# A change to a kernel

A Trainium2 kernel in raw Bass. Each change is traced through the code before it is run; then its result is given, and at the end why.

## The inputs

The reference program's inputs, by name, type and shape:

~~~text
r_dense_x: float32 [2048, 128]
ids: int32 [2048, 26]
tbl_0: float32 [1250, 128]
tbl_1: float32 [125000, 128]
tbl_2: float32 [1000, 128]
tbl_3: float32 [1000, 128]
tbl_4: float32 [12500, 128]
tbl_5: float32 [1250, 128]
tbl_6: float32 [12500, 128]
tbl_7: float32 [12500, 128]
tbl_8: float32 [1250, 128]
tbl_9: float32 [1250, 128]
tbl_10: float32 [12500, 128]
tbl_11: float32 [12500, 128]
tbl_12: float32 [1250, 128]
tbl_13: float32 [12500, 128]
tbl_14: float32 [1000, 128]
tbl_15: float32 [1000, 128]
tbl_16: float32 [12500, 128]
tbl_17: float32 [1000, 128]
tbl_18: float32 [12500, 128]
tbl_19: float32 [1250, 128]
tbl_20: float32 [1250, 128]
tbl_21: float32 [1250, 128]
tbl_22: float32 [1000, 128]
tbl_23: float32 [1000, 128]
tbl_24: float32 [1250, 128]
tbl_25: float32 [1000, 128]
W_top1: float32 [479, 512]
b_top1: float32 [512]
W_top2: float32 [512, 256]
b_top2: float32 [256]
W_top3: float32 [256, 1]
~~~

## The kernel

This version passes the check below.

~~~python
from contextlib import ExitStack
import numpy as np
import concourse.bass as bass
from concourse import mybir
F32 = mybir.dt.float32
F32R = mybir.dt.float32r
I32 = mybir.dt.int32
ALU = mybir.AluOpType
ACT = mybir.ActivationFunctionType
P = 128
D = 128
TABLES = 26
F = TABLES + 1
HID1, HID2 = 512, 256
HALF = 2 * P
TILES, HALVES = 16, 8
VROWS = 125
CHUNKS = [8] * 8 + [10] * 2
KEPT = len(CHUNKS)
CHUNK_AT = [sum(CHUNKS[:n]) for n in range(KEPT + 1)]
UNIT = 2
UNITS = CHUNK_AT[KEPT] // UNIT
HOTS = 10
PAIRS = KEPT // 2
IDS = 3
SIZES = sorted(set(CHUNKS))
ROW_NO_AT = {n: sum(SIZES[:i]) for i, n in enumerate(SIZES)}
GATHERED = TABLES - KEPT
GROUPS = [range(f, min(f + 4, GATHERED)) for f in range(0, GATHERED, 4)]
TURNS = len(GROUPS)
FEATS = 2
FPAD = 32
BATCH = 8
BATCHES = 4
WIDTH = 3
RECTS = [(3, 5), (6, 8), (9, 11), (12, 14), (15, 18), (18, 20), (21, 24), (24, 26), (1, 2)]
RECT_AT = [sum(x[1] for x in RECTS[:n]) for n in range(len(RECTS))]
ZP_CHUNKS = 4
PACK = 16 * len(RECTS)
OUTS = 7
def feat_turns():
    order = [("tile", 0, n) for n in range(TURNS)] + [("pair", 0, 0), ("pair", 0, 1)]
    for n in range(TURNS):
        order += [("tile", 1, n)]
        if n + 2 < PAIRS:
            order += [("pair", 0, n + 2)]
    order += [("pair", 1, 0), ("pair", 1, 1)]
    for t in range(2, TILES):
        h = t // 2
        if t % 2 == 0:
            order += [("tile", t, 0), ("pair", h, 2), ("tile", t, 1), ("pair", h, 3), ("tile", t, 2),
                      ("tile", t, 3), ("pair", h, 4)]
        else:
            order += [("tile", t, n) for n in range(TURNS)]
            if h + 1 < HALVES:
                order += [("pair", h + 1, 0), ("pair", h + 1, 1)]
    return {x: n for n, x in enumerate(order)}
def units_before(h, n):
    return UNITS * h + CHUNK_AT[n] // UNIT
FEAT_AT = feat_turns()
def bass_dlrm_tower(nc, dense_t, ids_gathered, ids_kept, gathered, kept, w1, b1, w2, b2, w3, out):
    with ExitStack() as ctx:
        def sb(name, shape, dt=F32):
            return ctx.enter_context(nc.sbuf_tensor(name, shape, dt))
        def lo(name, shape):
            at = (nc.sbuf_base + 31) // 32 * 32
            part = ctx.enter_context(nc.sbuf_tensor(name, shape, F32R, align_bytes=32))
            return part, nc.alloc_sbuf_tensor_at(f"{name}_before", shape, F32, offset=at)
        def pb(name, shape):
            return ctx.enter_context(nc.psum_tensor(name, shape, F32))
        def sem(name):
            return ctx.enter_context(nc.semaphore(name))
        ident = sb("ident", [P, P])
        row_int, row_no = sb("row_int", [P, sum(SIZES)], I32), sb("row_no", [P, sum(SIZES)])
        table_hi = sb("table_hi", [VROWS, CHUNK_AT[KEPT], D], F32R)
        table_lo, table = lo("table_lo", [VROWS, CHUNK_AT[KEPT], D])
        ids_now = sb("ids_now", [P, TILES, GATHERED], I32)
        rows = sb("rows", [P, GATHERED, D])
        ids_row = sb("ids_row", [P, IDS, 2, HALF], I32)
        hot = sb("hot", [P, HOTS, UNIT, HALF], F32R)
        dense = sb("dense", [P, HALF])
        feat = [sb(f"feat{i}", [P, P * FPAD]) for i in range(FEATS)]
        stage = sb("stage", [P, KEPT, P])
        z = sb("z", [P, TABLES, P])
        zp = [sb(f"zp{i}", [P, ZP_CHUNKS, HALF]) for i in range(2)]
        w1_sb = sb("w1_sb", [P, ZP_CHUNKS, HID1])
        w2_sb = sb("w2_sb", [P, HID1 // P, HID2])
        w3_sb = sb("w3_sb", [P, HID2 // P])
        b1_sb = sb("b1_sb", [P, HID1 // P])
        b2_sb = sb("b2_sb", [P, HID2 // P])
        hid1 = sb("hid1", [P, HID1 // P, HALF])
        hid2 = sb("hid2", [P, HID2 // P, HALF])
        y = sb("y", [1, HALF])
        ps_feat = [pb(f"ps_feat{i}", [P, 512]) for i in range(2)]
        ps_gram = [pb(f"ps_gram{i}", [P, BATCH, P]) for i in range(2)]
        ps_mlp = [pb(f"ps_mlp{i}", [P, 512]) for i in range(2)]
        constants_set = sem("constants_set")
        ident_ready = sem("ident_ready")
        row_no_ready = sem("row_no_ready")
        pads_ready = sem("pads_ready")
        weights_landed = sem("weights_landed")
        biases_landed = sem("biases_landed")
        table_landed = [sem(f"table_landed{n}") for n in range(KEPT)]
        hi_ready, lo_ready = sem("hi_ready"), sem("lo_ready")
        ids_landed = sem("ids_landed")
        rows_landed = [sem(f"rows_landed{n}") for n in range(TURNS)]
        ids_row_landed = [sem(f"ids_row_landed{i}") for i in range(IDS)]
        dense_landed, dense_put = sem("dense_landed"), sem("dense_put")
        hot_built, hot_free = sem("hot_built"), sem("hot_free")
        turned, emptied = sem("turned"), sem("emptied")
        unstaged = sem("unstaged")
        gram_done = sem("gram_done")
        z_by_act, z_by_dve = sem("z_by_act"), sem("z_by_dve")
        packed = [sem(f"packed{i}") for i in range(4)]
        packed_dense = [sem(f"packed_dense{i}") for i in range(2)]
        mlp_done, mlp_copied = sem("mlp_done"), sem("mlp_copied")
        y_written = sem("y_written")
        block = ctx.enter_context(nc.Block())
        def feature(t, first, stop):
            return feat[t % FEATS][:].rearrange("d (c j f) -> d f j c", j=4, f=FPAD)[:, first:stop, :, :]
        def by_group(x):
            return x.rearrange("d f (j c) -> d f j c", j=4)
        @block.sync
        def _(sp):
            def load_ids_row(h, p):
                at = PAIRS * h + p
                if at >= IDS:
                    sp.wait_ge(hot_built, units_before((at - IDS) // PAIRS, 2 * ((at - IDS) % PAIRS) + 2))
                sp.dma_start(ids_row[:, at % IDS, :, :],
                             ids_kept[2 * p:2 * p + 2, h * HALF:(h + 1) * HALF].partition_broadcast(P)
                             ).then_inc(ids_row_landed[at % IDS], 16)
            def load_table(n):
                sp.dma_start(table[:, CHUNK_AT[n]:CHUNK_AT[n + 1], :].rearrange("p c d -> p (c d)"),
                             kept[n].rearrange("(p c) d -> p (c d)", c=CHUNKS[n])).then_inc(table_landed[n], 16)
            def load_dense(h):
                if h > 0:
                    sp.wait_ge(dense_put, 2 * h)
                sp.dma_start(dense[:], dense_t[:, h * HALF:(h + 1) * HALF]).then_inc(dense_landed, 16)
            def pack(t):
                h = t // 2
                if t % 2 == 0:
                    if h >= 2:
                        sp.wait_ge(mlp_done, OUTS * (h - 2) + HID1 // P)
                    sp.dma_start(zp[h % 2][:, ZP_CHUNKS - 1, :], dense_t[:, h * HALF:(h + 1) * HALF]
                                 ).then_inc(packed_dense[h % 2], 16)
                sp.wait_ge(z_by_act, BATCHES * (t + 1))
                sp.wait_ge(z_by_dve, BATCHES * (t + 1))
                q = 32 * (t % 4)
                for (g, height), at in zip(RECTS, RECT_AT):
                    sp.dma_start(zp[h % 2][at:at + height, 0:WIDTH, P * (t % 2):P * (t % 2 + 1)],
                                 z[q:q + height, g - 1:g - 1 + WIDTH, :]).then_inc(packed[t % 4], 16)
            sp.dma_start(ids_now[:].rearrange("p t f -> p (t f)"), ids_gathered).then_inc(ids_landed, 16)
            for p in range(PAIRS):
                load_ids_row(0, p)
                load_table(2 * p)
                load_table(2 * p + 1)
            load_dense(0)
            sp.dma_start(w1_sb[:], w1).then_inc(weights_landed, 16)
            sp.dma_start(w2_sb[:], w2.rearrange("(k p) m -> p k m", p=P)).then_inc(weights_landed, 16)
            sp.dma_start(w3_sb[:], w3).then_inc(biases_landed, 16)
            sp.dma_start(b1_sb[:], b1).then_inc(biases_landed, 16)
            sp.dma_start(b2_sb[:], b2).then_inc(biases_landed, 16)
            for t in range(TILES + 2):
                h = t // 2
                if t % 2 == 0 and 0 < h < HALVES:
                    load_ids_row(h, 4)
                if t >= 2:
                    pack(t - 2)
                if t % 2 == 0 and h + 1 < HALVES:
                    load_ids_row(h + 1, 0)
                if t % 2 == 1 and h + 1 < HALVES:
                    for p in range(1, 4):
                        load_ids_row(h + 1, p)
                    load_dense(h + 1)
        @block.gpsimd
        def _(pool):
            for n in SIZES:
                nc.gpsimd.iota(row_int[:, ROW_NO_AT[n]:ROW_NO_AT[n] + n], [[1, n]], base=0, channel_multiplier=n
                               ).then_inc(row_no_ready, 1)
            pool.wait_ge(constants_set, 1)
            nc.gpsimd.affine_select(out=ident[:], in_=ident[:], compare_op=ALU.not_equal, fill=1.0, base=0,
                                    pattern=[[-1, P]], channel_multiplier=1).then_inc(ident_ready, 1)
            pool.wait_ge(ids_landed, 16)
            for t in range(TILES):
                for n, group in enumerate(GROUPS):
                    if t >= 1:
                        pool.wait_ge(turned, TURNS * (t - 1) + n + 1)
                    for f in group:
                        nc.gpsimd.indirect_dma_start(
                            rows[:, f, :], None, gathered[f],
                            bass.IndirectOffsetOnAxis(ap=ids_now[:, t, f:f + 1], axis=0),
                        ).then_inc(rows_landed[n], 16)
        @block.tensor
        def _(pe):
            def bank_free(at):
                if at >= 2:
                    pe.wait_ge(emptied, at - 1)
            def turn(t, n):
                if t >= TILES:
                    return
                at = FEAT_AT["tile", t, n]
                pe.wait_ge(rows_landed[n], 16 * len(GROUPS[n]) * (t + 1))
                bank_free(at)
                for k, f in enumerate(GROUPS[n]):
                    mm = nc.tensor.transpose(ps_feat[at % 2][:, k * P:(k + 1) * P], rows[:, f, :], ident[:])
                mm.then_inc(turned, 1)
            def look_up(h, p):
                if h >= HALVES:
                    return
                at = FEAT_AT["pair", h, p]
                bank_free(at)
                for k in range(2):
                    n = 2 * p + k
                    if h == 0:
                        pe.wait_ge(lo_ready, n + 1)
                    for i in range(CHUNKS[n] // UNIT):
                        u = units_before(h, n) + i
                        pe.wait_ge(hot_built, u + 1)
                        for c in range(UNIT):
                            ch = UNIT * i + c
                            for part in (table_hi, table_lo):
                                mm = nc.tensor.matmul(ps_feat[at % 2][:, k * HALF:(k + 1) * HALF],
                                                      part[:, CHUNK_AT[n] + ch, :], hot[0:VROWS, u % HOTS, c, :],
                                                      start=(ch == 0 and part is table_hi),
                                                      stop=(ch == CHUNKS[n] - 1 and part is table_lo))
                        mm.then_inc(hot_free, 1)
            def products(t, b):
                if t < 0 or t >= TILES:
                    return
                x = feat[t % FEATS]
                if b == 0:
                    pe.wait_ge(emptied, max(FEAT_AT["tile", t, TURNS - 1], FEAT_AT["pair", t // 2, PAIRS - 1]) + 1)
                    pe.wait_ge(dense_put, t + 1)
                    if t % 2 == 1:
                        pe.wait_ge(unstaged, t // 2 + 1)
                    if t < FEATS:
                        pe.wait_ge(pads_ready, FEATS)
                at = BATCHES * t + b
                if at >= 2:
                    pe.wait_ge(z_by_act, at - 1)
                    pe.wait_ge(z_by_dve, at - 1)
                for c in range(BATCH):
                    four = x[:, P * (BATCH * b + c):P * (BATCH * b + c + 1)]
                    mm = nc.tensor.matmul(ps_gram[at % 2][:, c, 0:4 * F], four,
                                          four.rearrange("d (j f) -> d j f", f=FPAD)[:, :, 0:F], start=True, stop=True)
                mm.then_inc(gram_done, 1)
            def layer1(h, n):
                if h < 0:
                    return
                at = OUTS * h + n
                if n == 0:
                    for t in (2 * h, 2 * h + 1):
                        pe.wait_ge(packed[t % 4], PACK * (t // 4 + 1))
                    pe.wait_ge(packed_dense[h % 2], 16 * (h // 2 + 1))
                    if h == 0:
                        pe.wait_ge(weights_landed, 16 * 2)
                if at >= 2:
                    pe.wait_ge(mlp_copied, at - 1)
                for c in range(ZP_CHUNKS):
                    mm = nc.tensor.matmul(ps_mlp[at % 2][:, 0:HALF], w1_sb[:, c, n * P:(n + 1) * P], zp[h % 2][:, c, :],
                                          start=(c == 0), stop=(c == ZP_CHUNKS - 1))
                mm.then_inc(mlp_done, 1)
            def layer2(h, n):
                if h < 0:
                    return
                at = OUTS * h + HID1 // P + n
                pe.wait_ge(mlp_copied, at - 1)
                for c in range(HID1 // P):
                    if n == 0:
                        pe.wait_ge(mlp_copied, OUTS * h + c + 1)
                    mm = nc.tensor.matmul(ps_mlp[at % 2][:, 0:HALF], w2_sb[:, c, n * P:(n + 1) * P], hid1[:, c, :],
                                          start=(c == 0), stop=(c == HID1 // P - 1))
                mm.then_inc(mlp_done, 1)
            def layer3(h):
                if h < 0:
                    return
                if h == 0:
                    pe.wait_ge(biases_landed, 16 * 3)
                at = OUTS * h + OUTS - 1
                pe.wait_ge(mlp_copied, at)
                for c in range(HID2 // P):
                    mm = nc.tensor.matmul(ps_mlp[at % 2][0:1, 0:HALF], w3_sb[:, c:c + 1], hid2[:, c, :],
                                          start=(c == 0), stop=(c == HID2 // P - 1))
                mm.then_inc(mlp_done, 1)
            def even(t):
                h = t // 2
                turn(t, 0)
                products(t - 1, 0)
                look_up(h, 2)
                turn(t, 1)
                products(t - 1, 1)
                look_up(h, 3)
                turn(t, 2)
                layer2(h - 3, 0)
                products(t - 1, 2)
                layer2(h - 3, 1)
                turn(t, 3)
                look_up(h, 4)
                products(t - 1, 3)
                layer3(h - 3)
            def odd(t):
                h = t // 2
                for b in range(BATCHES):
                    turn(t, b)
                    products(t - 1, b)
                    layer1(h - 2, b)
                look_up(h + 1, 0)
                look_up(h + 1, 1)
            pe.wait_ge(ident_ready, 1)
            for n in range(TURNS):
                turn(0, n)
            look_up(0, 0)
            look_up(0, 1)
            for n in range(TURNS):
                turn(1, n)
                if n + 2 < PAIRS:
                    look_up(0, n + 2)
            for b in range(BATCHES):
                products(0, b)
            look_up(1, 0)
            look_up(1, 1)
            for t in range(2, TILES, 2):
                even(t)
                odd(t + 1)
            late = HALVES - 3
            products(TILES - 1, 0)
            layer2(late, 0)
            products(TILES - 1, 1)
            layer2(late, 1)
            products(TILES - 1, 2)
            layer3(late)
            products(TILES - 1, 3)
            for h in (late + 1, late + 2):
                for n in range(HID1 // P):
                    layer1(h, n)
                layer2(h, 0)
                layer2(h, 1)
                layer3(h)
        def copy_products(eng, copy, js, done, t, b):
            if t < 0 or t >= TILES:
                return
            at = BATCHES * t + b
            eng.wait_ge(gram_done, at + 1)
            if t >= 4 and b == 0:
                eng.wait_ge(packed[t % 4], PACK * (t // 4))
            q = 32 * (t % 4)
            for j in js:
                op = copy(z[q:q + 32, :, 32 * j + BATCH * b:32 * j + BATCH * (b + 1)],
                          ps_gram[at % 2][32 * j:32 * (j + 1), :, F * j + 1:F * (j + 1)].rearrange("p c g -> p g c"))
            op.then_inc(done, 1)
        @block.scalar
        def _(act):
            copy = nc.scalar.copy
            def empty_turn(t, n):
                if t >= TILES:
                    return
                at = FEAT_AT["tile", t, n]
                act.wait_ge(turned, TURNS * t + n + 1)
                if t >= FEATS and n == 0:
                    act.wait_ge(gram_done, BATCHES * (t - FEATS + 1))
                group = GROUPS[n]
                copy(feature(t, group.start, group.stop),
                     by_group(ps_feat[at % 2][:, 0:P * len(group)].rearrange("d (f s) -> d f s", s=P))
                     ).then_inc(emptied, 1)
            def empty_pair(h, p):
                if h >= HALVES:
                    return
                at = FEAT_AT["pair", h, p]
                act.wait_ge(hot_free, units_before(h, 2 * p + 2))
                two = ps_feat[at % 2][:].rearrange("d (f s) -> d f s", s=HALF)
                if p == 0 and h >= 1:
                    act.wait_ge(gram_done, BATCHES * (2 * h - 1))
                copy(feature(2 * h, GATHERED + 2 * p, GATHERED + 2 * p + 2), by_group(two[:, :, 0:P]))
                if p == 0 and h >= 1:
                    act.wait_ge(unstaged, h)
                copy(stage[:, 2 * p:2 * p + 2, :], two[:, :, P:HALF]).then_inc(emptied, 1)
            def take(t, b):
                copy_products(act, copy, (2, 3), z_by_act, t, b)
            def result1(h, n):
                if h < 0:
                    return
                at = OUTS * h + n
                if n == 0 and h == 0:
                    act.wait_ge(biases_landed, 16 * 3)
                act.wait_ge(mlp_done, at + 1)
                nc.scalar.activation(hid1[:, n, :], ps_mlp[at % 2][:, 0:HALF], ACT.Relu,
                                     bias=b1_sb[:, n:n + 1]).then_inc(mlp_copied, 1)
            def result2(h, n):
                if h < 0:
                    return
                at = OUTS * h + HID1 // P + n
                act.wait_ge(mlp_done, at + 1)
                nc.scalar.activation(hid2[:, n, :], ps_mlp[at % 2][:, 0:HALF], ACT.Relu,
                                     bias=b2_sb[:, n:n + 1]).then_inc(mlp_copied, 1)
            def store_y(h):
                if h < 0:
                    return
                at = OUTS * h + OUTS - 1
                act.wait_ge(mlp_done, at + 1)
                if h > 0:
                    act.wait_ge(y_written, 16 * h)
                copy(y[:], ps_mlp[at % 2][0:1, 0:HALF]).then_inc(mlp_copied, 1)
                act.wait_ge(mlp_copied, at + 1)
                act.dma_start(out[h * HALF:(h + 1) * HALF, :].rearrange("b o -> o b"), y[:]).then_inc(y_written, 16)
            def even(t):
                h = t // 2
                empty_turn(t, 0)
                take(t - 1, 0)
                empty_pair(h, 2)
                empty_turn(t, 1)
                take(t - 1, 1)
                empty_pair(h, 3)
                empty_turn(t, 2)
                result2(h - 3, 0)
                take(t - 1, 2)
                result2(h - 3, 1)
                empty_turn(t, 3)
                empty_pair(h, 4)
                take(t - 1, 3)
                store_y(h - 3)
            def odd(t):
                h = t // 2
                for b in range(BATCHES):
                    empty_turn(t, b)
                    take(t - 1, b)
                    result1(h - 2, b)
                empty_pair(h + 1, 0)
                empty_pair(h + 1, 1)
            def split_table(n):
                act.wait_ge(table_landed[n], 16)
                chunks = slice(CHUNK_AT[n], CHUNK_AT[n + 1])
                copy(table_hi[:, chunks, :], table[:, chunks, :]).then_inc(hi_ready, 1)
            for n in range(TURNS):
                empty_turn(0, n)
                split_table(n)
            empty_pair(0, 0)
            split_table(4)
            split_table(5)
            empty_pair(0, 1)
            for n in range(TURNS):
                empty_turn(1, n)
                if n < 2:
                    split_table(6 + 2 * n)
                    split_table(7 + 2 * n)
                if n + 2 < PAIRS:
                    empty_pair(0, n + 2)
            for b in range(BATCHES):
                take(0, b)
            empty_pair(1, 0)
            empty_pair(1, 1)
            for t in range(2, TILES, 2):
                even(t)
                odd(t + 1)
            late = HALVES - 3
            take(TILES - 1, 0)
            result2(late, 0)
            take(TILES - 1, 1)
            result2(late, 1)
            take(TILES - 1, 2)
            store_y(late)
            take(TILES - 1, 3)
            for h in (late + 1, late + 2):
                for n in range(HID1 // P):
                    result1(h, n)
                result2(h, 0)
                result2(h, 1)
                store_y(h)
            act.wait_ge(y_written, 16 * HALVES)
        @block.vector
        def _(dve):
            copy = nc.vector.tensor_copy
            def build(h, p):
                if h >= HALVES:
                    return
                at = PAIRS * h + p
                dve.wait_ge(ids_row_landed[at % IDS], 16 * (at // IDS + 1))
                for n in (2 * p, 2 * p + 1):
                    no = ROW_NO_AT[CHUNKS[n]]
                    for i in range(CHUNKS[n] // UNIT):
                        u = units_before(h, n) + i
                        if u >= HOTS:
                            dve.wait_ge(hot_free, u - HOTS + 1)
                        for c in range(UNIT):
                            op = nc.vector.tensor_scalar(hot[0:VROWS, u % HOTS, c, :], ids_row[0:VROWS, at % IDS, n % 2, :],
                                                         row_no[0:VROWS, no + UNIT * i + c:no + UNIT * i + c + 1], None,
                                                         ALU.is_equal)
                        op.then_inc(hot_built, 1)
            def put_dense(t):
                if t >= TILES:
                    return
                dve.wait_ge(dense_landed, 16 * (t // 2 + 1))
                if t >= FEATS:
                    dve.wait_ge(gram_done, BATCHES * (t - FEATS + 1))
                copy(feature(t, TABLES, F)[:, 0, :, :],
                     dense[:, P * (t % 2):P * (t % 2 + 1)].rearrange("d (j c) -> d j c", j=4)).then_inc(dense_put, 1)
            def unstage(t):
                dve.wait_ge(emptied, FEAT_AT["pair", t // 2, PAIRS - 1] + 1)
                if t >= FEATS:
                    dve.wait_ge(gram_done, BATCHES * (t - FEATS + 1))
                copy(feature(t, GATHERED, TABLES), by_group(stage[:])).then_inc(unstaged, 1)
            def take(t, b):
                copy_products(dve, copy, (0, 1), z_by_dve, t, b)
            def even(t):
                h = t // 2
                build(h, 2)
                take(t - 1, 0)
                build(h, 3)
                take(t - 1, 1)
                put_dense(t)
                build(h, 4)
                take(t - 1, 2)
                take(t - 1, 3)
                build(h + 1, 0)
            def odd(t):
                h = t // 2
                unstage(t)
                put_dense(t)
                for b in range(BATCHES):
                    take(t - 1, b)
                build(h + 1, 1)
            def split_table(n):
                dve.wait_ge(hi_ready, n + 1)
                chunks = slice(CHUNK_AT[n], CHUNK_AT[n + 1])
                nc.vector.tensor_tensor(table_lo[:, chunks, :], table[:, chunks, :], table_hi[:, chunks, :].bitcast(F32),
                                        ALU.subtract).then_inc(lo_ready, 1)
            nc.vector.memset(ident[:], 0.0).then_inc(constants_set, 1)
            for i in range(FEATS):
                nc.vector.memset(feat[i][:].rearrange("d (s f) -> d s f", f=FPAD)[:, :, F:FPAD], 0.0
                                 ).then_inc(pads_ready, 1)
            dve.wait_ge(row_no_ready, len(SIZES))
            copy(row_no[:], row_int[:]).then_inc(row_no_ready, 1)
            dve.wait_ge(row_no_ready, len(SIZES) + 1)
            for p in range(PAIRS):
                build(0, p)
                split_table(2 * p)
                split_table(2 * p + 1)
            put_dense(0)
            build(1, 0)
            odd(1)
            for t in range(2, TILES, 2):
                even(t)
                odd(t + 1)
            for b in range(BATCHES):
                take(TILES - 1, b)
def lay_out_w1(w1, order):
    w = np.zeros((P, ZP_CHUNKS, w1.shape[1]), w1.dtype)
    i, j = np.triu_indices(F, k=1)
    row = np.full((F, F), -1)
    row[i, j] = row[j, i] = np.arange(len(i))
    done = set()
    for (first, height), at in zip(RECTS, RECT_AT):
        for c in range(WIDTH):
            g = first + c
            if g in done:
                continue
            done.add(g)
            n = min(g, height)
            w[at:at + n, c] = w1[row[order[:n], order[g]]]
    w[:, ZP_CHUNKS - 1] = w1[len(i):]
    return w
def kernel(**inputs):
    import concourse.bacc as bacc
    from concourse.bass_utils import run_bass_kernel_spmd
    x = {k: np.asarray(v) for k, v in inputs.items()}
    tables = [x[f"tbl_{f}"] for f in range(TABLES)]
    kept = sorted(range(TABLES), key=lambda f: len(tables[f]))[:KEPT]
    gathered = [f for f in range(TABLES) if f not in kept]
    order = np.array(gathered + kept + [TABLES])
    arrays = {"in_dense_t": np.ascontiguousarray(x["r_dense_x"].T)}
    arrays["in_ids_gathered"] = np.ascontiguousarray(
        x["ids"][:, gathered].reshape(TILES, P, GATHERED).transpose(1, 0, 2).reshape(P, TILES * GATHERED))
    arrays["in_ids_kept"] = np.ascontiguousarray(x["ids"][:, kept].T)
    for f in range(TABLES):
        arrays[f"in_tbl_{f}"] = tables[f]
    arrays["in_w1"] = lay_out_w1(x["W_top1"], order)
    arrays["in_b1"] = np.ascontiguousarray(x["b_top1"].reshape(-1, P).T)
    arrays["in_w2"] = x["W_top2"]
    arrays["in_b2"] = np.ascontiguousarray(x["b_top2"].reshape(-1, P).T)
    arrays["in_w3"] = np.ascontiguousarray(x["W_top3"].reshape(-1, P).T)
    nc = bacc.Bacc("TRN2", target_bir_lowering=False, num_devices=1)
    aps = {k: nc.dram_tensor(k, a.shape, mybir.dt.from_np(a.dtype), kind="ExternalInput").ap()
           for k, a in arrays.items()}
    out = nc.dram_tensor("out_y", (x["ids"].shape[0], 1), F32, kind="ExternalOutput").ap()
    bass_dlrm_tower(nc, aps["in_dense_t"], aps["in_ids_gathered"], aps["in_ids_kept"],
                    [aps[f"in_tbl_{f}"] for f in gathered], [aps[f"in_tbl_{f}"] for f in kept],
                    aps["in_w1"], aps["in_b1"], aps["in_w2"], aps["in_b2"], aps["in_w3"], out)
    r = run_bass_kernel_spmd(nc, [arrays], core_ids=[0])
    return r.results[0]["out_y"]
~~~

## The check

Each version is built for the chip and then run in the instruction-level simulator with its race detector on. The run must end, and the outputs must be finite and agree with the reference within bounds. A version can fail by a data race, a semaphore race, a deadlock, NaN or inf, wrong values, a read of memory that it has not written, or a refusal by the build. The simulator fills memory that was never written with NaN and refuses most reads of bytes that still belong to an earlier tile.

## Change 1, to the kernel above

~~~diff
--- before.py
+++ after.py
@@ -20,9 +20,9 @@
 CHUNK_AT = [sum(CHUNKS[:n]) for n in range(KEPT + 1)]
 UNIT = 2
 UNITS = CHUNK_AT[KEPT] // UNIT
-HOTS = 10
-PAIRS = KEPT // 2
-IDS = 3
+HOTS = 4
+QUAD = 4 * P
+IDS = 4
 SIZES = sorted(set(CHUNKS))
 ROW_NO_AT = {n: sum(SIZES[:i]) for i, n in enumerate(SIZES)}
 GATHERED = TABLES - KEPT
@@ -39,24 +39,22 @@
 PACK = 16 * len(RECTS)
 OUTS = 7
 def feat_turns():
-    order = [("tile", 0, n) for n in range(TURNS)] + [("pair", 0, 0), ("pair", 0, 1)]
-    for n in range(TURNS):
-        order += [("tile", 1, n)]
-        if n + 2 < PAIRS:
-            order += [("pair", 0, n + 2)]
-    order += [("pair", 1, 0), ("pair", 1, 1)]
+    order = [("tile", 0, n) for n in range(TURNS)]
+    for n in range(KEPT):
+        order += [("table", 0, n)]
+        if n < TURNS:
+            order += [("tile", 1, n)]
     for t in range(2, TILES):
-        h = t // 2
-        if t % 2 == 0:
-            order += [("tile", t, 0), ("pair", h, 2), ("tile", t, 1), ("pair", h, 3), ("tile", t, 2),
-                      ("tile", t, 3), ("pair", h, 4)]
+        if t % 4 == 0:
+            for n in range(KEPT):
+                order += [("table", t // 4, n)]
+                if n < TURNS:
+                    order += [("tile", t, n)]
         else:
             order += [("tile", t, n) for n in range(TURNS)]
-            if h + 1 < HALVES:
-                order += [("pair", h + 1, 0), ("pair", h + 1, 1)]
     return {x: n for n, x in enumerate(order)}
-def units_before(h, n):
-    return UNITS * h + CHUNK_AT[n] // UNIT
+def units_before(q, n):
+    return UNITS * q + CHUNK_AT[n] // UNIT
 FEAT_AT = feat_turns()
 def bass_dlrm_tower(nc, dense_t, ids_gathered, ids_kept, gathered, kept, w1, b1, w2, b2, w3, out):
     with ExitStack() as ctx:
@@ -76,11 +74,11 @@
         table_lo, table = lo("table_lo", [VROWS, CHUNK_AT[KEPT], D])
         ids_now = sb("ids_now", [P, TILES, GATHERED], I32)
         rows = sb("rows", [P, GATHERED, D])
-        ids_row = sb("ids_row", [P, IDS, 2, HALF], I32)
-        hot = sb("hot", [P, HOTS, UNIT, HALF], F32R)
+        ids_row = sb("ids_row", [P, IDS, QUAD], I32)
+        hot = sb("hot", [P, HOTS, UNIT, QUAD], F32R)
         dense = sb("dense", [P, HALF])
         feat = [sb(f"feat{i}", [P, P * FPAD]) for i in range(FEATS)]
-        stage = sb("stage", [P, KEPT, P])
+        stage = sb("stage", [P, 3, KEPT, P])
         z = sb("z", [P, TABLES, P])
         zp = [sb(f"zp{i}", [P, ZP_CHUNKS, HALF]) for i in range(2)]
         w1_sb = sb("w1_sb", [P, ZP_CHUNKS, HID1])
@@ -122,12 +120,14 @@
             return x.rearrange("d f (j c) -> d f j c", j=4)
         @block.sync
         def _(sp):
-            def load_ids_row(h, p):
-                at = PAIRS * h + p
+            def load_ids_row(q, n):
+                if q >= TILES // 4:
+                    return
+                at = KEPT * q + n
                 if at >= IDS:
-                    sp.wait_ge(hot_built, units_before((at - IDS) // PAIRS, 2 * ((at - IDS) % PAIRS) + 2))
-                sp.dma_start(ids_row[:, at % IDS, :, :],
-                             ids_kept[2 * p:2 * p + 2, h * HALF:(h + 1) * HALF].partition_broadcast(P)
+                    sp.wait_ge(hot_built, units_before((at - IDS) // KEPT, (at - IDS) % KEPT + 1))
+                sp.dma_start(ids_row[:, at % IDS, :],
+                             ids_kept[n:n + 1, q * QUAD:(q + 1) * QUAD].rearrange("o s -> (o s)").partition_broadcast(P)
                              ).then_inc(ids_row_landed[at % IDS], 16)
             def load_table(n):
                 sp.dma_start(table[:, CHUNK_AT[n]:CHUNK_AT[n + 1], :].rearrange("p c d -> p (c d)"),
@@ -150,28 +150,35 @@
                     sp.dma_start(zp[h % 2][at:at + height, 0:WIDTH, P * (t % 2):P * (t % 2 + 1)],
                                  z[q:q + height, g - 1:g - 1 + WIDTH, :]).then_inc(packed[t % 4], 16)
             sp.dma_start(ids_now[:].rearrange("p t f -> p (t f)"), ids_gathered).then_inc(ids_landed, 16)
-            for p in range(PAIRS):
-                load_ids_row(0, p)
-                load_table(2 * p)
-                load_table(2 * p + 1)
+            for n in range(KEPT):
+                load_ids_row(0, n)
+                load_table(n)
             load_dense(0)
             sp.dma_start(w1_sb[:], w1).then_inc(weights_landed, 16)
             sp.dma_start(w2_sb[:], w2.rearrange("(k p) m -> p k m", p=P)).then_inc(weights_landed, 16)
             sp.dma_start(w3_sb[:], w3).then_inc(biases_landed, 16)
             sp.dma_start(b1_sb[:], b1).then_inc(biases_landed, 16)
             sp.dma_start(b2_sb[:], b2).then_inc(biases_landed, 16)
-            for t in range(TILES + 2):
-                h = t // 2
-                if t % 2 == 0 and 0 < h < HALVES:
-                    load_ids_row(h, 4)
-                if t >= 2:
-                    pack(t - 2)
-                if t % 2 == 0 and h + 1 < HALVES:
-                    load_ids_row(h + 1, 0)
-                if t % 2 == 1 and h + 1 < HALVES:
-                    for p in range(1, 4):
-                        load_ids_row(h + 1, p)
-                    load_dense(h + 1)
+            load_dense(1)
+            for n in range(IDS):
+                load_ids_row(1, n)
+            pack(0)
+            pack(1)
+            for q in range(1, TILES // 4):
+                load_dense(2 * q)
+                for n in range(IDS, 7):
+                    load_ids_row(q, n)
+                pack(4 * q - 2)
+                for n in range(7, KEPT):
+                    load_ids_row(q, n)
+                pack(4 * q - 1)
+                load_dense(2 * q + 1)
+                for n in range(IDS):
+                    load_ids_row(q + 1, n)
+                pack(4 * q)
+                pack(4 * q + 1)
+            pack(TILES - 2)
+            pack(TILES - 1)
         @block.gpsimd
         def _(pool):
             for n in SIZES:
@@ -204,35 +211,31 @@
                 for k, f in enumerate(GROUPS[n]):
                     mm = nc.tensor.transpose(ps_feat[at % 2][:, k * P:(k + 1) * P], rows[:, f, :], ident[:])
                 mm.then_inc(turned, 1)
-            def look_up(h, p):
-                if h >= HALVES:
-                    return
-                at = FEAT_AT["pair", h, p]
+            def look_up(q, n):
+                at = FEAT_AT["table", q, n]
                 bank_free(at)
-                for k in range(2):
-                    n = 2 * p + k
-                    if h == 0:
-                        pe.wait_ge(lo_ready, n + 1)
-                    for i in range(CHUNKS[n] // UNIT):
-                        u = units_before(h, n) + i
-                        pe.wait_ge(hot_built, u + 1)
-                        for c in range(UNIT):
-                            ch = UNIT * i + c
-                            for part in (table_hi, table_lo):
-                                mm = nc.tensor.matmul(ps_feat[at % 2][:, k * HALF:(k + 1) * HALF],
-                                                      part[:, CHUNK_AT[n] + ch, :], hot[0:VROWS, u % HOTS, c, :],
-                                                      start=(ch == 0 and part is table_hi),
-                                                      stop=(ch == CHUNKS[n] - 1 and part is table_lo))
-                        mm.then_inc(hot_free, 1)
+                if q == 0:
+                    pe.wait_ge(lo_ready, n + 1)
+                for i in range(CHUNKS[n] // UNIT):
+                    u = units_before(q, n) + i
+                    pe.wait_ge(hot_built, u + 1)
+                    for c in range(UNIT):
+                        ch = UNIT * i + c
+                        for part in (table_hi, table_lo):
+                            mm = nc.tensor.matmul(ps_feat[at % 2][:], part[:, CHUNK_AT[n] + ch, :],
+                                                  hot[0:VROWS, u % HOTS, c, :],
+                                                  start=(ch == 0 and part is table_hi),
+                                                  stop=(ch == CHUNKS[n] - 1 and part is table_lo))
+                    mm.then_inc(hot_free, 1)
             def products(t, b):
                 if t < 0 or t >= TILES:
                     return
                 x = feat[t % FEATS]
                 if b == 0:
-                    pe.wait_ge(emptied, max(FEAT_AT["tile", t, TURNS - 1], FEAT_AT["pair", t // 2, PAIRS - 1]) + 1)
+                    pe.wait_ge(emptied, max(FEAT_AT["tile", t, TURNS - 1], FEAT_AT["table", t // 4, KEPT - 1]) + 1)
                     pe.wait_ge(dense_put, t + 1)
-                    if t % 2 == 1:
-                        pe.wait_ge(unstaged, t // 2 + 1)
+                    if t % 4 > 0:
+                        pe.wait_ge(unstaged, t // 4 * 3 + t % 4)
                     if t < FEATS:
                         pe.wait_ge(pads_ready, FEATS)
                 at = BATCHES * t + b
@@ -282,55 +285,65 @@
                     mm = nc.tensor.matmul(ps_mlp[at % 2][0:1, 0:HALF], w3_sb[:, c:c + 1], hid2[:, c, :],
                                           start=(c == 0), stop=(c == HID2 // P - 1))
                 mm.then_inc(mlp_done, 1)
-            def even(t):
-                h = t // 2
-                turn(t, 0)
-                products(t - 1, 0)
-                look_up(h, 2)
-                turn(t, 1)
-                products(t - 1, 1)
-                look_up(h, 3)
-                turn(t, 2)
-                layer2(h - 3, 0)
-                products(t - 1, 2)
-                layer2(h - 3, 1)
-                turn(t, 3)
-                look_up(h, 4)
-                products(t - 1, 3)
-                layer3(h - 3)
-            def odd(t):
-                h = t // 2
-                for b in range(BATCHES):
-                    turn(t, b)
-                    products(t - 1, b)
-                    layer1(h - 2, b)
-                look_up(h + 1, 0)
-                look_up(h + 1, 1)
             pe.wait_ge(ident_ready, 1)
             for n in range(TURNS):
                 turn(0, n)
-            look_up(0, 0)
-            look_up(0, 1)
-            for n in range(TURNS):
-                turn(1, n)
-                if n + 2 < PAIRS:
-                    look_up(0, n + 2)
+            for n in range(KEPT):
+                look_up(0, n)
+                if n < TURNS:
+                    turn(1, n)
             for b in range(BATCHES):
                 products(0, b)
-            look_up(1, 0)
-            look_up(1, 1)
-            for t in range(2, TILES, 2):
-                even(t)
-                odd(t + 1)
-            late = HALVES - 3
-            products(TILES - 1, 0)
-            layer2(late, 0)
-            products(TILES - 1, 1)
-            layer2(late, 1)
-            products(TILES - 1, 2)
-            layer3(late)
-            products(TILES - 1, 3)
-            for h in (late + 1, late + 2):
+            for b in range(BATCHES):
+                turn(2, b)
+                products(1, b)
+            for q in range(1, TILES // 4):
+                for b in range(BATCHES):
+                    turn(4 * q - 1, b)
+                    products(4 * q - 2, b)
+                    if b == 1:
+                        layer2(2 * q - 3, 0)
+                    elif b == 2:
+                        layer2(2 * q - 3, 1)
+                layer3(2 * q - 3)
+                for n in range(5):
+                    look_up(q, n)
+                    if n < TURNS:
+                        turn(4 * q, n)
+                for b in range(BATCHES):
+                    products(4 * q - 1, b)
+                    look_up(q, 5 + b)
+                look_up(q, 9)
+                for b in range(BATCHES):
+                    turn(4 * q + 1, b)
+                    products(4 * q, b)
+                    layer1(2 * q - 2, b)
+                turn(4 * q + 2, 0)
+                products(4 * q + 1, 0)
+                layer2(2 * q - 2, 0)
+                layer2(2 * q - 2, 1)
+                turn(4 * q + 2, 1)
+                products(4 * q + 1, 1)
+                layer3(2 * q - 2)
+                layer1(2 * q - 1, 0)
+                turn(4 * q + 2, 2)
+                products(4 * q + 1, 2)
+                layer1(2 * q - 1, 1)
+                turn(4 * q + 2, 3)
+                products(4 * q + 1, 3)
+                layer1(2 * q - 1, 2)
+                layer1(2 * q - 1, 3)
+            for b in range(BATCHES):
+                turn(TILES - 1, b)
+                products(TILES - 2, b)
+                if b == 1:
+                    layer2(HALVES - 3, 0)
+                elif b == 2:
+                    layer2(HALVES - 3, 1)
+            layer3(HALVES - 3)
+            for b in range(BATCHES):
+                products(TILES - 1, b)
+            for h in (HALVES - 2, HALVES - 1):
                 for n in range(HID1 // P):
                     layer1(h, n)
                 layer2(h, 0)
@@ -362,18 +375,16 @@
                 copy(feature(t, group.start, group.stop),
                      by_group(ps_feat[at % 2][:, 0:P * len(group)].rearrange("d (f s) -> d f s", s=P))
                      ).then_inc(emptied, 1)
-            def empty_pair(h, p):
-                if h >= HALVES:
-                    return
-                at = FEAT_AT["pair", h, p]
-                act.wait_ge(hot_free, units_before(h, 2 * p + 2))
-                two = ps_feat[at % 2][:].rearrange("d (f s) -> d f s", s=HALF)
-                if p == 0 and h >= 1:
-                    act.wait_ge(gram_done, BATCHES * (2 * h - 1))
-                copy(feature(2 * h, GATHERED + 2 * p, GATHERED + 2 * p + 2), by_group(two[:, :, 0:P]))
-                if p == 0 and h >= 1:
-                    act.wait_ge(unstaged, h)
-                copy(stage[:, 2 * p:2 * p + 2, :], two[:, :, P:HALF]).then_inc(emptied, 1)
+            def empty_table(q, n):
+                at = FEAT_AT["table", q, n]
+                act.wait_ge(hot_free, units_before(q, n + 1))
+                if n == 0 and q > 0:
+                    act.wait_ge(gram_done, BATCHES * (4 * q - 1))
+                copy(feature(4 * q, GATHERED + n, GATHERED + n + 1),
+                     by_group(ps_feat[at % 2][:, 0:P].rearrange("d (f s) -> d f s", f=1)))
+                if n == 0 and q > 0:
+                    act.wait_ge(unstaged, 3 * q)
+                copy(stage[:, :, n, :], ps_feat[at % 2][:, P:QUAD].rearrange("d (r s) -> d r s", r=3)).then_inc(emptied, 1)
             def take(t, b):
                 copy_products(act, copy, (2, 3), z_by_act, t, b)
             def result1(h, n):
@@ -402,30 +413,6 @@
                 copy(y[:], ps_mlp[at % 2][0:1, 0:HALF]).then_inc(mlp_copied, 1)
                 act.wait_ge(mlp_copied, at + 1)
                 act.dma_start(out[h * HALF:(h + 1) * HALF, :].rearrange("b o -> o b"), y[:]).then_inc(y_written, 16)
-            def even(t):
-                h = t // 2
-                empty_turn(t, 0)
-                take(t - 1, 0)
-                empty_pair(h, 2)
-                empty_turn(t, 1)
-                take(t - 1, 1)
-                empty_pair(h, 3)
-                empty_turn(t, 2)
-                result2(h - 3, 0)
-                take(t - 1, 2)
-                result2(h - 3, 1)
-                empty_turn(t, 3)
-                empty_pair(h, 4)
-                take(t - 1, 3)
-                store_y(h - 3)
-            def odd(t):
-                h = t // 2
-                for b in range(BATCHES):
-                    empty_turn(t, b)
-                    take(t - 1, b)
-                    result1(h - 2, b)
-                empty_pair(h + 1, 0)
-                empty_pair(h + 1, 1)
             def split_table(n):
                 act.wait_ge(table_landed[n], 16)
                 chunks = slice(CHUNK_AT[n], CHUNK_AT[n + 1])
@@ -433,33 +420,64 @@
             for n in range(TURNS):
                 empty_turn(0, n)
                 split_table(n)
-            empty_pair(0, 0)
-            split_table(4)
-            split_table(5)
-            empty_pair(0, 1)
-            for n in range(TURNS):
-                empty_turn(1, n)
-                if n < 2:
-                    split_table(6 + 2 * n)
-                    split_table(7 + 2 * n)
-                if n + 2 < PAIRS:
-                    empty_pair(0, n + 2)
+            for n in range(KEPT):
+                empty_table(0, n)
+                if n + TURNS < KEPT:
+                    split_table(n + TURNS)
+                if n < TURNS:
+                    empty_turn(1, n)
             for b in range(BATCHES):
                 take(0, b)
-            empty_pair(1, 0)
-            empty_pair(1, 1)
-            for t in range(2, TILES, 2):
-                even(t)
-                odd(t + 1)
-            late = HALVES - 3
-            take(TILES - 1, 0)
-            result2(late, 0)
-            take(TILES - 1, 1)
-            result2(late, 1)
-            take(TILES - 1, 2)
-            store_y(late)
-            take(TILES - 1, 3)
-            for h in (late + 1, late + 2):
+            for b in range(BATCHES):
+                empty_turn(2, b)
+                take(1, b)
+            for q in range(1, TILES // 4):
+                for b in range(BATCHES):
+                    empty_turn(4 * q - 1, b)
+                    take(4 * q - 2, b)
+                    if b == 1:
+                        result2(2 * q - 3, 0)
+                    elif b == 2:
+                        result2(2 * q - 3, 1)
+                store_y(2 * q - 3)
+                for n in range(5):
+                    empty_table(q, n)
+                    if n < TURNS:
+                        empty_turn(4 * q, n)
+                for b in range(BATCHES):
+                    take(4 * q - 1, b)
+                    empty_table(q, 5 + b)
+                empty_table(q, 9)
+                for b in range(BATCHES):
+                    empty_turn(4 * q + 1, b)
+                    take(4 * q, b)
+                    result1(2 * q - 2, b)
+                empty_turn(4 * q + 2, 0)
+                take(4 * q + 1, 0)
+                result2(2 * q - 2, 0)
+                result2(2 * q - 2, 1)
+                empty_turn(4 * q + 2, 1)
+                take(4 * q + 1, 1)
+                store_y(2 * q - 2)
+                result1(2 * q - 1, 0)
+                empty_turn(4 * q + 2, 2)
+                take(4 * q + 1, 2)
+                result1(2 * q - 1, 1)
+                empty_turn(4 * q + 2, 3)
+                take(4 * q + 1, 3)
+                result1(2 * q - 1, 2)
+                result1(2 * q - 1, 3)
+            for b in range(BATCHES):
+                empty_turn(TILES - 1, b)
+                take(TILES - 2, b)
+                if b == 1:
+                    result2(HALVES - 3, 0)
+                elif b == 2:
+                    result2(HALVES - 3, 1)
+            store_y(HALVES - 3)
+            for b in range(BATCHES):
+                take(TILES - 1, b)
+            for h in (HALVES - 2, HALVES - 1):
                 for n in range(HID1 // P):
                     result1(h, n)
                 result2(h, 0)
@@ -469,22 +487,21 @@
         @block.vector
         def _(dve):
             copy = nc.vector.tensor_copy
-            def build(h, p):
-                if h >= HALVES:
-                    return
-                at = PAIRS * h + p
+            def build(q, n):
+                if q >= TILES // 4:
+                    return
+                at = KEPT * q + n
                 dve.wait_ge(ids_row_landed[at % IDS], 16 * (at // IDS + 1))
-                for n in (2 * p, 2 * p + 1):
-                    no = ROW_NO_AT[CHUNKS[n]]
-                    for i in range(CHUNKS[n] // UNIT):
-                        u = units_before(h, n) + i
-                        if u >= HOTS:
-                            dve.wait_ge(hot_free, u - HOTS + 1)
-                        for c in range(UNIT):
-                            op = nc.vector.tensor_scalar(hot[0:VROWS, u % HOTS, c, :], ids_row[0:VROWS, at % IDS, n % 2, :],
-                                                         row_no[0:VROWS, no + UNIT * i + c:no + UNIT * i + c + 1], None,
-                                                         ALU.is_equal)
-                        op.then_inc(hot_built, 1)
+                no = ROW_NO_AT[CHUNKS[n]]
+                for i in range(CHUNKS[n] // UNIT):
+                    u = units_before(q, n) + i
+                    if u >= HOTS:
+                        dve.wait_ge(hot_free, u - HOTS + 1)
+                    for c in range(UNIT):
+                        op = nc.vector.tensor_scalar(hot[0:VROWS, u % HOTS, c, :], ids_row[0:VROWS, at % IDS, :],
+                                                     row_no[0:VROWS, no + UNIT * i + c:no + UNIT * i + c + 1], None,
+                                                     ALU.is_equal)
+                    op.then_inc(hot_built, 1)
             def put_dense(t):
                 if t >= TILES:
                     return
@@ -494,30 +511,12 @@
                 copy(feature(t, TABLES, F)[:, 0, :, :],
                      dense[:, P * (t % 2):P * (t % 2 + 1)].rearrange("d (j c) -> d j c", j=4)).then_inc(dense_put, 1)
             def unstage(t):
-                dve.wait_ge(emptied, FEAT_AT["pair", t // 2, PAIRS - 1] + 1)
+                dve.wait_ge(emptied, FEAT_AT["table", t // 4, KEPT - 1] + 1)
                 if t >= FEATS:
                     dve.wait_ge(gram_done, BATCHES * (t - FEATS + 1))
-                copy(feature(t, GATHERED, TABLES), by_group(stage[:])).then_inc(unstaged, 1)
+                copy(feature(t, GATHERED, TABLES), by_group(stage[:, t % 4 - 1, :, :])).then_inc(unstaged, 1)
             def take(t, b):
                 copy_products(dve, copy, (0, 1), z_by_dve, t, b)
-            def even(t):
-                h = t // 2
-                build(h, 2)
-                take(t - 1, 0)
-                build(h, 3)
-                take(t - 1, 1)
-                put_dense(t)
-                build(h, 4)
-                take(t - 1, 2)
-                take(t - 1, 3)
-                build(h + 1, 0)
-            def odd(t):
-                h = t // 2
-                unstage(t)
-                put_dense(t)
-                for b in range(BATCHES):
-                    take(t - 1, b)
-                build(h + 1, 1)
             def split_table(n):
                 dve.wait_ge(hi_ready, n + 1)
                 chunks = slice(CHUNK_AT[n], CHUNK_AT[n + 1])
@@ -530,16 +529,45 @@
             dve.wait_ge(row_no_ready, len(SIZES))
             copy(row_no[:], row_int[:]).then_inc(row_no_ready, 1)
             dve.wait_ge(row_no_ready, len(SIZES) + 1)
-            for p in range(PAIRS):
-                build(0, p)
-                split_table(2 * p)
-                split_table(2 * p + 1)
+            build(0, 0)
+            for n in range(KEPT):
+                split_table(n)
+                if n + 1 < KEPT:
+                    build(0, n + 1)
             put_dense(0)
-            build(1, 0)
-            odd(1)
-            for t in range(2, TILES, 2):
-                even(t)
-                odd(t + 1)
+            put_dense(1)
+            unstage(1)
+            for b in range(BATCHES):
+                take(0, b)
+            put_dense(2)
+            unstage(2)
+            for b in range(BATCHES):
+                take(1, b)
+            for q in range(1, TILES // 4):
+                put_dense(4 * q - 1)
+                unstage(4 * q - 1)
+                build(q, 0)
+                for b in range(BATCHES):
+                    take(4 * q - 2, b)
+                for n in range(1, 5):
+                    build(q, n)
+                put_dense(4 * q)
+                build(q, 5)
+                for b in range(BATCHES):
+                    take(4 * q - 1, b)
+                    build(q, 6 + b)
+                put_dense(4 * q + 1)
+                unstage(4 * q + 1)
+                for b in range(BATCHES):
+                    take(4 * q, b)
+                put_dense(4 * q + 2)
+                unstage(4 * q + 2)
+                for b in range(BATCHES):
+                    take(4 * q + 1, b)
+            put_dense(TILES - 1)
+            unstage(TILES - 1)
+            for b in range(BATCHES):
+                take(TILES - 2, b)
             for b in range(BATCHES):
                 take(TILES - 1, b)
 def lay_out_w1(w1, order):
~~~

### Trace

1. The diff, hunk by hunk.
- Constants: `HOTS` 10 to 4, `IDS` 3 to 4, `QUAD = 512`, `PAIRS` gone.
- `feat_turns`: new order of uses of the two `ps_feat` banks, keyed "tile" and "table". `units_before(q, n)` counts per quad.
- Buffers: `ids_row` [P,4,512], `hot` [P,4,2,512], `stage` [P,3,KEPT,P].
- SP: `load_ids_row(q, n)` per table, prologue and main loop rewritten, `load_dense` and `pack` moved.
- PE: `look_up(q, n)` fills one whole bank, `products` waits on "table" and a new `unstaged` count, schedule rewritten.
- ACT: `empty_table` replaces `empty_pair`, schedule rewritten.
- DVE: `build(q, n)` per table, `unstage` reads `stage[:, t % 4 - 1]`, prologue now alternates `split_table(n)` with `build(0, n + 1)`, schedule rewritten.

2. Space. Bytes per partition: ident 512, row_int and row_no 144, the table pair 86016 (84*512 twice), ids_now 1024, rows 8192, ids_row 8192, hot 16384, dense 1024, feat 32768, stage 15360, z 13312, zp 8192, w1 8192, w2 4096, w3/b1/b2 32, hid1 4096, hid2 2048, y 1024. Total 210608. The Trainium skill's SBUF page puts the usable space near 208 KiB, 212992 bytes. About 2.3 KiB remain, enough for padding of the small tensors. PSUM: 2 + 4 + 2 banks, 8 in all, unchanged.

3. Operand legality. The matmul output `ps_feat[at % 2][:]` is 512 fp32 columns, exactly one 2 KiB bank, which the skill's PSUM page permits for one matmul. The moving operand `hot[0:VROWS, u % HOTS, c, :]` is 125 by 512, within 128 by 512. `start` is true only for chunk 0 of table_hi, so one accumulation group owns the bank. `empty_table` copies [P,1,4,32] to the same shape, and [P,3,128] to `stage[:, :, n, :]` of the same shape. No refusal appears.

4. Do the PE and ACT orders match `FEAT_AT`? First trips: tile 0 takes 0 to 3; ("table",0,0)=4, ("tile",1,0)=5, up to ("tile",1,3)=11, then tables 4 to 9 take 12 to 17. PE issues `look_up(0, n)` then `turn(1, n)`, and ACT `empty_table(0, n)` then `empty_turn(1, n)`, the same order. Tile 2 takes 18 to 21, tile 3 22 to 25, and quad 1 starts at 26 with table and tile 4 alternating. PE at q=1 issues turn(3), then look_up(1,0..4) with turn(4), then look_up(1,5..9): consistent. The last quad gives tiles 11, 12, 13, 14, then tile 15 after the loop. `bank_free` waits `emptied >= at - 1`, the emptying of use at-2. This closes.

5. Ids slots. Table 4 reuses slot 0 after `hot_built >= units_before(0, 1)` = 4, so all reads of table 0 have finished, and the previous landing on that semaphore has been consumed. Table 8 waits for 20. `ids_row_landed[at % IDS]` reaches 16 per load, and `build` waits 16*(at//4+1). Ordered.

6. Prologue cycle between `hot` and `lo_ready`. The `hot` ring now holds 4 units. `build` has `if u >= HOTS: dve.wait_ge(hot_free, u - HOTS + 1)`. PE frees a unit only in `look_up`, which at q=0 first does `pe.wait_ge(lo_ready, n + 1)`. `lo_ready` rises in DVE's `split_table(n)`. DVE runs
`build(0, 0)`, then for each n `split_table(n)` and `build(0, n + 1)`.
So table n+1 is built before it is split. Question: does any build need a unit of its own table freed?

7. First trips. build(0,0): units 0 to 3, no wait. split 0 gives `lo_ready` 1; it waits `hi_ready` 1 from ACT's split_table(0), which waits only for the emptying of turn 0 and a landed table. build(0,1): units 4 to 7 need `hot_free` 1 to 4, all of table 0, which `look_up(0, 0)` supplies after `lo_ready` 1. That closes for the first pair.

8. Middle trips. For tables 1 to 7 with 4 units each, build(0,n) has units 4n to 4n+3 and needs `hot_free` 4n-3 to 4n, entirely table n-1's units. Those are split already. ACT supplies `hi_ready`: splits 0 to 3 come in turn 0, then split n+4 follows `empty_table(0, n)`, which needs only table n looked up. Before build(0,7), split 6 needs ACT past `empty_table(0, 2)`: available. The chain moves on.

9. Table 8. `CHUNKS = [8] * 8 + [10] * 2`, so tables 8 and 9 have 10 chunks, 5 units. units_before(0,8) = 64/2 = 32. build(0,8), issued at n=7 after split_table(7), covers units 32 to 36. Unit 32 waits `hot_free` 29, unit 33 waits 30, unit 34 waits 31, unit 35 waits 32: all within tables 0 to 7. Unit 36 waits `hot_free >= 36 - 4 + 1` = 33. Tables 0 to 7 give exactly 32 increments. The 33rd is from unit 32, the first unit of table 8 in `look_up(0, 8)`.

10. Can that increment arrive? `look_up(0, 8)` opens with `pe.wait_ge(lo_ready, 9)`. The ninth increment is `split_table(8)` on DVE, the loop's next trip, behind the blocked `build(0, 8)` in the same in-order program. DVE waits for PE's 33rd `hot_free`; PE waits for DVE's ninth `lo_ready`. No other line increments either semaphore. ACT stops at `empty_table(0, 8)`, waiting `hot_free >= units_before(0, 9)` = 37. The cycle does not depend on timing. With ten slots the wait would have been `hot_free` 27, so the shrink of `HOTS` is what meets the five-unit table.

11. Does an earlier fault come first? Up to that point `hot` slots are overwritten only after `hot_free`, `stage` and `feat[0]` are written by ACT at disjoint tables, `feat[1]` by tile 1's turns, the pads by DVE at columns 27 to 31, and no `products` has been issued. `table_lo` overlays `table`: the subtract reads and writes the same bytes elementwise after `hi_ready`, and ACT's read of that part finished before `hi_ready`. No race or unwritten read precedes the stop.

12. Remaining places, briefly. In steady state every build of quad q ≥ 1 has no `lo_ready` dependency. `unstaged` counts 3 per quad: `t // 4 * 3 + t % 4` gives 1, 2, 3, then 4 for t=5, consistent with the order of `unstage` calls. These are never reached.

13. Weighing: the only fault found is the cycle at unit 36, and it holds on every schedule. Space is tight yet fits. The forecast is a deadlock in the prologue, with DVE at `hot_free` 33 and PE at `lo_ready` 9.

Verdict before the run: it deadlocks (chance of passing: 3 in 100).

### Result

The version deadlocked.

~~~text
DeadlockException: Deadlock detected!
simulate(): machine quiescent with 20 timeline(s) still parked — deadlock:
  core 0 I-1414: parked on SemWait { wait: SyncWait { sync_type: semaphore, id: 117, ant_name: Some("lo_ready"), wait_mode: sem_ge_imm, wait_value: Some(9), wait_reg: None }, receive_overhead_ns: 12 }
  core 0 I-3527: parked on SemWait { wait: SyncWait { sync_type: semaphore, id: 130, ant_name: Some("hot_free"), wait_mode: sem_ge_imm, wait_value: Some(37), wait_reg: None }, receive_overhead_ns: 8 }
  core 0 I-4233: parked on SemWait { wait: SyncWait { sync_type: semaphore, id: 130, ant_name: Some("hot_free"), wait_mode: sem_ge_imm, wait_value: Some(33), wait_reg: None }, receive_overhead_ns: 7 }
[cut]
~~~

## Trying a fix

Steps 9 and 10 found this. I-4233 is DVE at `hot_free` 33, I-1414 is PE at `lo_ready` 9, and I-3527 is ACT at `hot_free` 37; the list is cut. Each split must precede its own table's build, since a fifth `hot` slot would not fit.

~~~diff
--- before.py
+++ after.py
@@ -530,9 +530,7 @@
             copy(row_no[:], row_int[:]).then_inc(row_no_ready, 1)
             dve.wait_ge(row_no_ready, len(SIZES) + 1)
-            build(0, 0)
             for n in range(KEPT):
                 split_table(n)
-                if n + 1 < KEPT:
-                    build(0, n + 1)
+                build(0, n)
             put_dense(0)
             put_dense(1)
~~~

Unit 36 still needs `hot_free` 33, but `lo_ready` 9 now precedes `build(0, 8)`; unit 41's need for 38 is met likewise. Splits 8 and 9 need ACT past `empty_table(0, 4)` and `empty_table(0, 5)`, whose tables are already built. Space and counts stay unchanged. Later quads have no `lo_ready` wait, and a walk through their `dense`, `stage` and `packed` waits closes. The risk is a fault in that unreached code. Chance of passing: 90 in 100.

The patched version passed the check.

The run confirms that the prologue's wait cycle is gone and that the later quads, never reached before, pass this check; the patched version was not run on a chip. It cures the fault but orders more than needed: "Each split must precede its own table's build" holds for tables 8 and 9 alone. The four-unit builds of tables 0 to 7 lose their possible overlap with the wait for their own `hi_ready`.

## Why change 1 failed

The rule comes from the code: with the units of all earlier tables freed, a build issued before its own table's split may not need more than `HOTS` units. In the passing kernel ten slots held the ten units of the last pair; its unit 41 waited for 32, the count of tables 0 to 7.

A chip would hang too (not run): no other line raises either semaphore, and the Trainium skill's page on debugging hangs lists unsatisfiable semaphore waits as a cause.

The trace in hindsight. Steps 6 and 10 slip in saying that `look_up` begins with the `lo_ready` wait, since `bank_free(at)` comes before it. For table 8 that wait can be met, so the conclusion stands. Step 9 and the cycle named in step 10 decided the case, and both hold. The run reaching the simulator settles the tight space of step 2, and the patched version, with the same buffers, bears out the schedule and the `unstaged` counts of steps 4 and 12 under this check. The trace named no second fault, and none showed.

To carry over. When a ring is made smaller, compare its slots with the largest group built ahead of a step that the ring's consumer also needs from the same engine. Count the odd-sized last groups too, here five units against four slots.
